# A change to a kernel

A Trainium2 kernel in Tile. Each change is traced through the code before it is run; then its result is given, and at the end why.

## The inputs

From the reference program:

~~~python
kernel_name = 'mk_seq_postln_d1_jaxref_r4_426656'
_drawn_inputs = setup_inputs
def setup_inputs(seed: int=0):
    np.random.seed(seed)
    _w = jnp.asarray
    def _L0_attn_setup():
        import jax, jax.numpy as jnp
        import numpy as np
        from jax import lax
        H = 16
        MB = 16
        LR = 1.0
        ROPE_BASE = 10000.0
        LN_EPS = 1e-05
        def _rotate_half(u):
            u1, u2 = jnp.split(u, 2, axis=-1)
            return jnp.concatenate([-u2, u1], axis=-1)
        key = jax.random.key(seed)
        ks = jax.random.split(key, 4)
        B, S, D = (4, 1024, 512)
        x = jax.random.normal(ks[0], (B, S, D), dtype=jnp.float32)
        scale = 1.0 / np.sqrt(D)
        Wk = jax.random.normal(ks[1], (D, D), dtype=jnp.float32) * scale
        Wv = jax.random.normal(ks[2], (D, D), dtype=jnp.float32) * scale
        Wo = jax.random.normal(ks[3], (D, D), dtype=jnp.float32) * scale
        ln_gamma = jnp.ones((D,), dtype=jnp.float32)
        ln_beta = jnp.zeros((D,), dtype=jnp.float32)
        return {'x': x, 'Wk': Wk, 'Wv': Wv, 'Wo': Wo, 'ln_gamma': ln_gamma, 'ln_beta': ln_beta}
    _L0_attn_in = _L0_attn_setup()
    def _L0_ffn_setup():
        import jax, jax.numpy as jnp
        import numpy as np
        H = 512
        E = 8
        TOPK = 2
        I_MOE = 256
        I_SH = 1024
        def _silu_and_mul(gu):
            g, u = jnp.split(gu, 2, axis=-1)
            return jax.nn.silu(g) * u
        key = jax.random.key(seed)
        ks = jax.random.split(key, 6)
        s = lambda *sh: 1.0 / np.sqrt(sh[-2])
        hidden_states = jax.random.normal(ks[0], (2, 256, H), dtype=jnp.float32)
        w_gate = jax.random.normal(ks[1], (H, E), dtype=jnp.float32) * (1.0 / np.sqrt(H))
        w_gate_up = jax.random.normal(ks[2], (E, H, 2 * I_MOE), dtype=jnp.float32) * (1.0 / np.sqrt(H))
        w_down = jax.random.normal(ks[3], (E, I_MOE, H), dtype=jnp.float32) * (1.0 / np.sqrt(I_MOE))
        w_sh_gate_up = jax.random.normal(ks[4], (H, 2 * I_SH), dtype=jnp.float32) * (1.0 / np.sqrt(H))
        w_sh_down = jax.random.normal(ks[5], (I_SH, H), dtype=jnp.float32) * (1.0 / np.sqrt(I_SH))
        return {'hidden_states': hidden_states, 'w_gate': w_gate, 'w_gate_up': w_gate_up, 'w_down': w_down, 'w_sh_gate_up': w_sh_gate_up, 'w_sh_down': w_sh_down}
    _L0_ffn_in = _L0_ffn_setup()
    _d = {'L0_attn_x': _L0_attn_in['x'], 'L0_attn_Wk': _L0_attn_in['Wk'], 'L0_attn_Wv': _L0_attn_in['Wv'], 'L0_attn_Wo': _L0_attn_in['Wo'], 'L0_attn_ln_gamma': _L0_attn_in['ln_gamma'], 'L0_attn_ln_beta': _L0_attn_in['ln_beta'], 'L0_ffn_w_gate': _L0_ffn_in['w_gate'], 'L0_ffn_w_gate_up': _L0_ffn_in['w_gate_up'], 'L0_ffn_w_down': _L0_ffn_in['w_down'], 'L0_ffn_w_sh_gate_up': _L0_ffn_in['w_sh_gate_up'], 'L0_ffn_w_sh_down': _L0_ffn_in['w_sh_down']}
    _x0 = _d['L0_attn_x']
    _d['L0_attn_x'] = jax.random.normal(jax.random.fold_in(jax.random.key(seed), 1), (4, 512, 512), dtype=_x0.dtype)
    del _x0
    return _d
def setup_inputs(seed=0):
    import zlib
    import numpy as np
    out = dict(_drawn_inputs(seed))
    spreads = {'L0_attn_ln_gamma': (1.0, 0.2), 'L0_attn_ln_beta': (0.0, 0.1)}
    factors = {}
    for name, (base, spread) in spreads.items():
        noise = np.random.default_rng([zlib.crc32(name.encode()), seed]).standard_normal(out[name].shape)
        drawn = base * np.exp(spread * noise) if base else spread * noise
        out[name] = jnp.asarray(drawn.astype(out[name].dtype))
    for name, factor in factors.items():
        out[name] = (out[name] * factor).astype(out[name].dtype)
    return out
~~~

## The kernel

This version passes the check below. Parts that the changes do not touch are left out, as marked.

~~~python
from contextlib import ExitStack
import numpy as np
import concourse.bass as bass
import concourse.tile as tile
from concourse import mybir
from concourse._compat import with_exitstack
from concourse.masks import make_identity
F32 = mybir.dt.float32
F16 = mybir.dt.float16
I32 = mybir.dt.int32
AF = mybir.ActivationFunctionType
ALU = mybir.AluOpType
AX = mybir.AxisListType
PSUM = bass.MemoryType.PSUM
DRAM = bass.MemoryType.DRAM
B, S, D, H, DH, MB = 4, 512, 512, 16, 32, 16
P = 128
NTOK = B * S
NT = NTOK // P
NK = D // P
NE = 8
NI = 256
NSH = 1024
WS = 64.0
LN_EPS = 1e-5
MAGIC = float(0x5F3759DF - (1 << 22))
NS = (2 * NTOK + NE * (P - 1)) // P
@with_exitstack
# ... lines 29 to 35 stand in the diff
    x1d = dram.tile([NTOK, D], F32, name="x1d")
    yd = dram.tile([NTOK, D], F32, name="yd")
    eod = dram.tile([NS * P, D], F32, name="eod")
    sm = ctx.enter_context(tc.tile_pool(name="sm", bufs=4))
    def pool(stack, name, bufs, **kw):
        return stack.enter_context(tc.tile_pool(name=name, bufs=bufs, **kw))
    pg = pool(ctx, "pg", 3, space=PSUM)
    rt = pool(ctx, "rt", 1)
    xr_ = pool(ctx, "xr", 2)
    shw = pool(ctx, "shw", 1)
    xtq = [None] * 4
    xtq[3] = pool(ctx, "xt3", 1)
    low = pool(ctx, "low", 1, side="right")
    xstk = [ExitStack() for _ in range(3)]
    for q in (2, 1, 0):
        xtq[q] = pool(xstk[q], f"xt{q}", 1, side="right")
    ident = const.tile([P, P], F32, name="ident")
    make_identity(nc, ident)
    att = ctx.enter_context(ExitStack())
    ac = pool(att, "ac", 1)
    wk = low.tile([P, NK, 2, D], F16, name="wk", tag="wa")
    wv = low.tile([P, NK, 2, D], F16, name="wv", tag="wb")
    wo = ac.tile([P, NK, 2, D], F16, name="wo")
    wld = att.enter_context(tc.tile_pool(name="wld", bufs=3))
    pw = att.enter_context(tc.tile_pool(name="pw", bufs=1, space=PSUM))
    pu = att.enter_context(tc.tile_pool(name="pu", bufs=1, space=PSUM))
    ld = att.enter_context(tc.tile_pool(name="ld", bufs=2))
    wrk = att.enter_context(tc.tile_pool(name="wrk", bufs=2))
    kv = att.enter_context(tc.tile_pool(name="kv", bufs=2))
    def split_w(pl, hi, lo, src, s=WS, t=None):
        if t is None:
            t = pl.tile([P, D], F32, name="wraw")
        SY.dma_start(t, src)
        A.activation(hi, t, AF.Copy, scale=s)
        V.scalar_tensor_tensor(lo, t, s, hi, ALU.mult, ALU.subtract)
        return t
    def prep_w(dst, src, k, scale, fold=None):
        return split_w(wld, dst[:, k, 0], dst[:, k, 1], src[:, k],
                       scale if fold is None else fold)
    def prod3(ps, lh, ll, w, k, first, last):
# ... lines 76 to 193 stand in the diff
        y = sm.tile([P, 1], F32, name="y")
        V.tensor_scalar(y.bitcast(I32), h.bitcast(I32), -0.5, MAGIC, ALU.mult, ALU.add)
        t = sm.tile([P, 1], F32, name="t")
        for i in range(3):
            V.tensor_tensor(t, y, y, ALU.mult)
            V.tensor_tensor(t, t, h, ALU.mult)
            if i < 2:
                V.scalar_tensor_tensor(y, t, 1.5, y, ALU.subtract, ALU.mult)
            else:
# ... lines 203 to 279 stand in the diff
    NF = NSH // P
    NH = NF // 2
    nsl = [0]
    sps = [pg, pg]
# ... lines 284 to 290 stand in the diff
            for k in range(NK):
# ... lines 292 to 309 stand in the diff
        def part(j, fs):
            cs = slice(j * P, (j + 1) * P)
            if j not in p_:
                p_[j] = sps[1].tile([P, D], F32, name="g")
            for f in fs:
                a = ahl[hf * NH + f]
                prod3(p_[j], a[:, 0, cs], a[:, 1, cs], wsd, hf * NH + f, f == 0, f == NH - 1)
        def finish(j):
            m = 4 * q + j
            if q >= 2:
                x1 = acc[m]
            else:
                x1 = xr_.tile([P, D], F32, name="x1r")
                SY.dma_start(x1, (yd if hf else x1d)[m * P:(m + 1) * P])
            with tc.high_priority():
                V.scalar_tensor_tensor(x1, p_[j], 1.0 / WS, x1, ALU.mult, ALU.add)
            if q >= 2 and hf:
                final_norm(m, x1)
            elif q < 2:
                SY.dma_start(yd[m * P:(m + 1) * P], x1)
        for j in range(4):
            if last and j < 2:
                part(j, range(NH - 1))
                if j == 0:
                    continue
                for jj in range(2):
                    part(jj, [NH - 1])
                    finish(jj)
                continue
            part(j, range(NH // 2))
            yield q, -1
            part(j, range(NH // 2, NH))
            finish(j)
            yield q, -1
    def shared(qs):
        pend = None
        for q in qs:
            ahl = {}
            for f in range(NF):
                yield from gate_up(q, f, ahl)
                if pend is not None:
                    yield from pend
                    pend = None
                if f % NH == NH - 1:
                    pend = down(q, f // NH, ahl)
        yield from pend
# ... lines 356 to 475 stand in the diff
    G.iota(iota_p, pattern=[[P, NT]], base=0, channel_multiplier=1,
           allow_small_or_imprecise_dtypes=True)
    iota_l = rt.tile([P, P], F32, name="iota_l")
    G.iota(iota_l, pattern=[[1, P]], base=0, channel_multiplier=0,
           allow_small_or_imprecise_dtypes=True)
    ones = rt.tile([P, P], F16, name="ones")
    G.memset(ones, 1.0)
    pidx = rt.tile([P, 1], F32, name="pidx")
    G.tensor_copy(pidx, iota_p[:, 0:1])
    tri = rt.tile([P, P], F16, name="tri")
    V.tensor_scalar(tri, iota_l, pidx, None, ALU.is_gt)
    NSP = 40
    TN = NT * NE
    w1 = rt.tile([P, NT], F32, name="w1")
    w2 = rt.tile([P, NT], F32, name="w2")
    s1 = rt.tile([P, NT], I32, name="s1")
    s2 = rt.tile([P, NT], I32, name="s2")
    inv = rt.tile([P, NSP], I32, name="inv")
    etile = rt.tile([P, NSP], I32, name="etile")
    def routing(fill):
        tmp_ = [0]
        def tmp(shape, dt=F32):
            tmp_[0] += 1
            return rtmp.tile(shape, dt, name=f"r{tmp_[0]}")
        def be(t):
            return t.rearrange("p (t o) -> p t o", o=1).to_broadcast([P, NT, NE])
        def bt(t, n=NT):
            return t.rearrange("p (o e) -> p o e", o=1).to_broadcast([P, n, t.shape[-1]])
        ie = iota_l[:, :NE]
        def onehot(l):
            mx = tmp([P, NT])
            V.tensor_reduce(mx, l, AX.X, ALU.max)
            eq = tmp([P, NT, NE])
            V.tensor_tensor(eq, l, be(mx), ALU.is_equal)
            V.scalar_tensor_tensor(eq, eq, -float(NE), bt(ie), ALU.mult, ALU.add)
            mn = tmp([P, NT])
            V.tensor_reduce(mn, eq, AX.X, ALU.min)
            V.tensor_tensor(eq, eq, be(mn), ALU.is_equal)
            return mx, eq
        m1, o1 = onehot(lg)
        l2 = tmp([P, NT, NE])
        V.scalar_tensor_tensor(l2, o1, -1e30, lg, ALU.mult, ALU.add)
        m2, o2 = onehot(l2)
        d = tmp([P, NT])
        V.tensor_tensor(d, m1, m2, ALU.subtract)
        A.activation(d, d, AF.Tanh, scale=0.5)
        V.tensor_scalar(w1, d, 0.5, 0.5, ALU.mult, ALU.add)
        V.tensor_scalar(w2, d, -0.5, 0.5, ALU.mult, ALU.add)
        mm = tmp([P, NT, NE], F16)
        V.tensor_tensor(mm, o1, o2, ALU.add)
        pump(fill, 5)
        rk = pr.tile([P, NT, NE], F32, name="g")
        PE.matmul(rk, tri, mm, start=True, stop=False, skip_group_check=True)
        for j in range(1, NT):
            PE.matmul(rk[:, j:], ones, mm[:, :NT - j], start=False, stop=(j == NT - 1),
                      skip_group_check=True)
        ct = pr.tile([P, NE], F32, name="g")
        for j in range(NT):
            PE.matmul(ct, ones, mm[:, j], start=(j == 0), stop=(j == NT - 1))
        ci = tmp([P, NE], I32)
        V.tensor_copy(ci, ct)
        V.tensor_scalar(ci, ci, P - 1, None, ALU.add)
        V.tensor_scalar(ci, ci, 7, None, ALU.arith_shift_right)
        cum = tmp([P, NE])
        V.tensor_copy(cum, ci)
        t8 = cum
        for sft in (1, 2, 4):
            n8 = tmp([P, NE])
            V.tensor_copy(n8[:, :sft], t8[:, :sft])
            V.tensor_tensor(n8[:, sft:], t8[:, sft:], t8[:, :NE - sft], ALU.add)
            t8 = n8
        base = tmp([P, NE])
        V.tensor_tensor(base, t8, cum, ALU.subtract)
        V.tensor_scalar(base, base, float(P), None, ALU.mult)
        le = tmp([P, NSP, NE])
        V.tensor_tensor(le, bt(t8, NSP),
                        iota_l[:, :NSP].rearrange("p (s o) -> p s o", o=1).to_broadcast([P, NSP, NE]),
                        ALU.is_le)
        ef = tmp([P, NSP])
        V.tensor_reduce(ef, le, AX.X, ALU.add)
        V.tensor_scalar(etile, ef, float(NE - 1), None, ALU.min)
        slot = tmp([P, NT, NE])
        V.tensor_tensor(slot, rk, bt(base), ALU.add)
        pi = pr.tile([P, NSP], F32, name="g")
        prod = tmp([P, NT, NE])
        pump(fill, 2)
        for ch, (o, si) in enumerate(((o1, s1), (o2, s2))):
            V.tensor_tensor(prod, o, slot, ALU.mult)
            sf = tmp([P, NT])
            V.tensor_reduce(sf, prod, AX.X, ALU.add)
            V.tensor_copy(si, sf)
            hi = tmp([P, NT], I32)
            V.tensor_scalar(hi, si, 7, None, ALU.arith_shift_right)
            hf = tmp([P, NT])
            V.tensor_copy(hf, hi)
            lf = tmp([P, NT])
            V.scalar_tensor_tensor(lf, hf, -float(P), sf, ALU.mult, ALU.add)
            for m in range(NT):
                if m % 4 == 0:
                    pump(fill, 2)
                ol = rtmp.tile([P, P], F16, name="ol", bufs=4)
                V.tensor_scalar(ol, iota_l, lf[:, m:m + 1], None, ALU.is_equal)
                oh = rtmp.tile([P, NSP], F16, name="oh", bufs=4)
                V.tensor_scalar(oh, iota_l[:, :NSP], hf[:, m:m + 1], iota_p[:, m:m + 1],
                                ALU.is_equal, ALU.mult)
                PE.matmul(pi, ol, oh, start=(ch == 0 and m == 0), stop=(ch == 1 and m == NT - 1))
        after.clear()
        after["V"] = V.tensor_copy(inv, pi)
    with tc.tile_pool(name="rtmp", bufs=1, side="right") as rtmp:
        routing(gsh)
    wstk = ExitStack()
    wex = pool(wstk, "wex", 1)
    NCH = NK + NI // P
    wea = wex.tile([P, NE, NCH, 2, D], F16, name="wea")
    slots = wea.rearrange("p e k h d -> p (e k) (h d)")
    AHEAD = 8
    with tc.tile_pool(name="wl2", bufs=2) as wl2, behind():
        for i in range(NE * NCH):
            e, k = divmod(i, NCH)
            t = None
            if i < NE * NCH - AHEAD:
                t = slots[:, NE * NCH - AHEAD + i % AHEAD].bitcast(F32)
            split_w(wl2, wea[:, e, k, 0], wea[:, e, k, 1],
                    wgu[e, :, k] if k < NK else wdn[e, :, k - NK], t=t)
    run_to(gsh, 1, 0)
    xstk[0].close()
    for _ in range(4):
        run_to(gsh, 1, NF - 1)
    xstk[1].close()
    regs = []
    rp_stk = ExitStack()
    rp = pool(rp_stk, "rp", 2, side="right")
    ex = {}
    def ex_load(s):
        if s % 8 == 0:
            _, r = nc.values_load_multi_w_load_instructions(
                etile[0:1, s:s + 8], engines=[mybir.EngineType.PE], min_val=0, max_val=NE - 1,
                skip_runtime_bounds_check_because="the minimum with NE - 1 bounds it")
            regs.extend(r)
        xg = rp.tile([P, D], F32, name="xg", bufs=4)
        G.indirect_dma_start(out=xg, out_offset=None, in_=x1d[:, :],
                             in_offset=bass.IndirectOffsetOnAxis(ap=inv[:, s:s + 1], axis=0))
        ex[s] = xg
    def ex_t(s):
        xg = ex[s]
        tp = pr.tile([P, NK, P], F32, name="g")
        for k in range(NK):
            PE.transpose(tp[:, k], xg[:, k * P:(k + 1) * P], ident)
        xh = rp.tile([P, 2, NK, P], F16, name="xgh")
        A.copy(xh[:, 0], tp)
        V.tensor_tensor(xh[:, 1], tp, xh[:, 0], ALU.subtract)
        ex[s] = xh
    def ex_up(s, part):
        e = bass.ds(regs[s], 1)
        if part == 0:
            ex[s] = (ex[s], pr.tile([P, 2 * NI], F32, name="g"))
        xh, gu = ex[s]
        for k in range(2 * part, 2 * part + 2):
            for i, (a, b) in enumerate(((0, 0), (0, 1), (1, 0))):
                PE.matmul(gu, xh[:, a, k], wea[:, e, k, b, :], start=(k == 0 and i == 0),
                          stop=(k == NK - 1 and i == 2))
        if part == 0:
            return
        sg = rp.tile([P, NI], F32, name="sge")
        A.activation(sg, gu[:, :NI], AF.Silu, scale=1.0 / WS)
        V.scalar_tensor_tensor(sg, gu[:, NI:], 1.0 / WS, sg, ALU.mult, ALU.mult)
        ex[s] = sg
    def ex_at(s):
        sg = ex[s]
        ta = pg.tile([P, 2, P], F32, name="g")
        for k in range(2):
            PE.transpose(ta[:, k], sg[:, k * P:(k + 1) * P], ident)
        ah = rp.tile([P, 2, 2, P], F16, name="ah")
        A.copy(ah[:, 0], ta)
        V.tensor_tensor(ah[:, 1], ta, ah[:, 0], ALU.subtract)
        ex[s] = ah
    def ex_dn(s):
        e = bass.ds(regs[s], 1)
        ah = ex.pop(s)
        eo = pg.tile([P, D], F32, name="g")
        for k in range(2):
            for i, (a, b) in enumerate(((0, 0), (0, 1), (1, 0))):
                PE.matmul(eo, ah[:, a, k], wea[:, e, NK + k, b, :], start=(k == 0 and i == 0),
                          stop=(k == 1 and i == 2))
        es = rp.tile([P, D], F32, name="es")
        A.activation(es, eo, AF.Copy, scale=1.0 / WS)
        SY.dma_start(eod[s * P:(s + 1) * P], es)
    def ok(s):
        return 0 <= s < NS
    g3 = shared([2, 3])
    for s in range(-4, NS + 1):
# ... lines 667 to 670 left out
        elif s == NS:
            pump(g3, 2)
# ... lines 673 to 676 left out
        elif s == NS:
            pump(g3, 2)
        if ok(s + 1):
            ex_t(s + 1)
        if s == 0:
            pump(gsh, 99)
        if ok(s - 1):
            ex_dn(s - 1)
    rp_stk.close()
    wstk.close()
    fin = pool(ctx, "fin", 4)
    def combine(m, y, src):
        e1 = fin.tile([P, D], F32, name="e1")
        G.indirect_dma_start(out=e1, out_offset=None, in_=eod[:, :],
                             in_offset=bass.IndirectOffsetOnAxis(ap=s1[:, m:m + 1], axis=0))
        e2 = fin.tile([P, D], F32, name="e2")
        G.indirect_dma_start(out=e2, out_offset=None, in_=eod[:, :],
                             in_offset=bass.IndirectOffsetOnAxis(ap=s2[:, m:m + 1], axis=0))
        SY.dma_start(y, src[m * P:(m + 1) * P])
        A.activation(e1, e1, AF.Copy, scale=w1[:, m:m + 1])
        V.scalar_tensor_tensor(e1, e2, w2[:, m:m + 1], e1, ALU.mult, ALU.add)
        G.tensor_tensor(y, e1, y, ALU.add)
    def final_norm(m, y):
        st = sm.tile([P, 6], F32, name="st")
        V.bn_stats(st, y)
        mv = sm.tile([P, 2], F32, name="mv")
        V.bn_aggr(mv, st)
        r = rstd(mv)
        nb = sm.tile([P, 1], F32, name="nb")
        V.tensor_scalar(nb, mv[:, 0:1], r, -1.0, ALU.mult, ALU.mult)
        A.activation(y, y, AF.Identity, scale=r, bias=nb)
        SY.dma_start(out[m * P:(m + 1) * P], y)
    for m in range(8, NT):
        acc[m] = fin.tile([P, D], F32, name=f"acc{m}", bufs=1)
        combine(m, acc[m], x1d)
# ... lines 712 to 731 left out
def layout(i):
    x = np.asarray(i["L0_attn_x"]).reshape(B, NT, 2, MB, D)
    xr = np.ascontiguousarray(x.transpose(1, 0, 3, 2, 4).reshape(NTOK, D))
    xT = np.ascontiguousarray(xr.reshape(NT, P, NK, P).transpose(0, 3, 2, 1))
# ... lines 736 to 766 left out
~~~

## The check

Each version is built for the chip and then run in the instruction-level simulator with its race detector on. The run must end, and the outputs must be finite and agree with the reference within bounds. A version can fail by a data race, a semaphore race, a deadlock, NaN or inf, wrong values, a read of memory that it has not written, or a refusal by the build. The simulator fills memory that was never written with NaN and refuses most reads of bytes that still belong to an earlier tile. Tile gives a tile its slot at its first write; tiles of one tag take their slots in the order in which the code first writes them, while other ready work may be reordered; a deadlock over slots is found when the kernel is built.

## Change 1, to the kernel above

~~~diff
--- before.py
+++ after.py
@@ -29,7 +29,10 @@
 def fused(ctx, tc, x, xT, wkT, wvT, woT, gamma, beta, cosT, sinT, wg, wgu, wdn,
           shg, shd, out, dbg=None):
     nc = tc.nc
-    ctx.enter_context(tc.manual_schedule(engines={mybir.EngineType.PE}))
+    ET = mybir.EngineType
+    pinned = ctx.enter_context(ExitStack())
+    pinned.enter_context(tc.manual_schedule(
+        engines={ET.PE, ET.DVE, ET.Activation, ET.Pool, ET.SP}))
     V, A, G, PE, SY = nc.vector, nc.scalar, nc.gpsimd, nc.tensor, nc.sync
     const = ctx.enter_context(tc.tile_pool(name="const", bufs=1))
     dram = ctx.enter_context(tc.tile_pool(name="dram", bufs=1, space=DRAM))
@@ -76,118 +79,254 @@
         PE.matmul(ps, lh, w[:, k, 0], start=first, stop=False)
         PE.matmul(ps, lh, w[:, k, 1], start=False, stop=False)
         PE.matmul(ps, ll, w[:, k, 0], start=False, stop=last)
-    kT, kn, vs, vfs = {}, {}, {}, {}
-    pj = {}
-    def load_x(m, eng=G):
-        xt = ld.tile([P, NK, P], F32, name="xt")
-        SY.dma_start(xt, xT[m])
-        xh = wrk.tile([P, NK, P], F16, name="xh")
-        A.copy(xh, xt)
-        xl = wrk.tile([P, NK, P], F16, name="xl")
-        eng.tensor_tensor(xl, xt, xh, ALU.subtract)
-        pj[m] = [xh, xl, None, None]
-    def proj_k(m, part):
-        st = pj[m]
-        if part == 0:
-            st[2] = pg.tile([P, D], F32, name="g")
-        kp = st[2]
-        for k in range(2 * part, 2 * part + 2):
-            prod3(kp, st[0][:, k], st[1][:, k], wk, k, k == 0, k == NK - 1)
-        if part == 0:
-            return
-        kp3 = kp.rearrange("p (h d) -> p h d", d=DH)
-        t1 = wrk.tile([P, H, DH], F32, name="t1")
-        t2 = wrk.tile([P, H, DH], F32, name="t2", bufs=1)
+    ev = []
+    def at(t, fn, *a):
+        ev.append((t, len(ev), fn, a))
+    def run_events():
+        for _, _, fn, a in sorted(ev, key=lambda e: e[:2]):
+            fn(*a)
+        ev.clear()
+    S = [dict() for _ in range(NT)]
+    PER = 16.15
+    C1 = 1.0 / WS
+    def tile_events(m, o):
+        d = S[m]
+        def load():
+            d["xt"] = ld.tile([P, NK, P], F32, name="xt")
+            SY.dma_start(d["xt"], xT[m])
+        def xh():
+            d["xh"] = wrk.tile([P, NK, P], F16, name="xh")
+            A.copy(d["xh"], d["xt"])
+        def xl():
+            d["xl"] = wrk.tile([P, NK, P], F16, name="xl")
+            (V if m == 0 else G).tensor_tensor(d["xl"], d["xt"], d["xh"], ALU.subtract)
+        def k_mm(part):
+            if part == 0:
+                d["kp"] = pg.tile([P, D], F32, name="g")
+            for k in range(2 * part, 2 * part + 2):
+                prod3(d["kp"], d["xh"][:, k], d["xl"][:, k], wk, k, k == 0, k == NK - 1)
+        def v_mm(part):
+            if part == 0:
+                d["vp"] = pg.tile([P, D], F32, name="g")
+            for k in range(2 * part, 2 * part + 2):
+                prod3(d["vp"], d["xh"][:, k], d["xl"][:, k], wv, k, k == 0, k == NK - 1)
         hf = DH // 2
-        V.tensor_tensor(t1, kp3, cosb[:, m:m + 1].to_broadcast([P, H, DH]), ALU.mult)
-        V.tensor_tensor(t2[:, :, :hf], kp3[:, :, hf:],
-                        sinb[:, m:m + 1, :hf].to_broadcast([P, H, hf]), ALU.mult)
-        V.tensor_tensor(t2[:, :, hf:], kp3[:, :, :hf],
-                        sinb[:, m:m + 1, hf:].to_broadcast([P, H, hf]), ALU.mult)
-        kf = t1.rearrange("p h d -> p (h d)")
-        G.tensor_tensor(kf, kf, t2.rearrange("p h d -> p (h d)"), ALU.add)
-        khl = wrk.tile([P, 2, D], F16, name="khl")
-        A.copy(khl[:, 0], kf)
-        G.tensor_tensor(khl[:, 1], kf, khl[:, 0], ALU.subtract)
-        st[3] = (kf, khl)
-    def proj_v(m):
-        st = pj[m]
-        vp = pg.tile([P, D], F32, name="g")
-        for k in range(NK):
-            prod3(vp, st[0][:, k], st[1][:, k], wv, k, k == 0, k == NK - 1)
-        vf = kv.tile([P, D], F32, name="vf", bufs=3)
-        A.activation(vf, vp, AF.Copy, scale=1.0 / WS)
-        vh = kv.tile([P, 2, D], F16, name="vh")
-        A.copy(vh[:, 0], vf)
-        G.tensor_tensor(vh[:, 1], vf, vh[:, 0], ALU.subtract)
-        vs[m], vfs[m] = vh, vf
-    def k_t(m):
-        kf, khl = pj[m][3]
-        k2 = kv.tile([P, 2, 2, D], F16, name="k2")
-        for c in range(2):
-            for u in range(2):
-                SY.dma_start(k2[u:P:2, c], khl[c:P:2])
-        tp = pg.tile([P, NK, P], F32, name="g")
-        for k in range(NK):
-            PE.transpose(tp[:, k], kf[:, k * P:(k + 1) * P], ident)
-        kt2 = kv.tile([P, 2, NK, P], F32, name="kt2")
-        tpv = tp.rearrange("p k (j c) -> p k j c", c=2)
-        for c in range(2):
-            A.activation(kt2[:, c].rearrange("p k (j u) -> p k j u", u=2),
+        def rope1():
+            d["t1"] = wrk.tile([P, H, DH], F32, name="t1")
+            kp3 = d["kp"].rearrange("p (h d) -> p h d", d=DH)
+            V.tensor_tensor(d["t1"], kp3, cosb[:, m:m + 1].to_broadcast([P, H, DH]), ALU.mult)
+        def rope2(i):
+            if i == 0:
+                d["t2"] = wrk.tile([P, H, DH], F32, name="t2", bufs=1)
+            kp3 = d["kp"].rearrange("p (h d) -> p h d", d=DH)
+            a, b = slice(i * hf, (i + 1) * hf), slice((1 - i) * hf, (2 - i) * hf)
+            V.tensor_tensor(d["t2"][:, :, a], kp3[:, :, b],
+                            sinb[:, m:m + 1, a].to_broadcast([P, H, hf]), ALU.mult)
+        def kadd():
+            d["kf"] = d["t1"].rearrange("p h d -> p (h d)")
+            G.tensor_tensor(d["kf"], d["kf"], d["t2"].rearrange("p h d -> p (h d)"), ALU.add)
+        def khi():
+            d["khl"] = wrk.tile([P, 2, D], F16, name="khl")
+            A.copy(d["khl"][:, 0], d["kf"])
+        def klo():
+            G.tensor_tensor(d["khl"][:, 1], d["kf"], d["khl"][:, 0], ALU.subtract)
+        def kdup():
+            d["k2"] = kv.tile([P, 2, 2, D], F16, name="k2")
+            for c in range(2):
+                for u in range(2):
+                    SY.dma_start(d["k2"][u:P:2, c], d["khl"][c:P:2])
+        def ktr():
+            d["tp"] = pg.tile([P, NK, P], F32, name="g")
+            for k in range(NK):
+                PE.transpose(d["tp"][:, k], d["kf"][:, k * P:(k + 1) * P], ident)
+        def kt2(c):
+            if c == 0:
+                d["kt2"] = kv.tile([P, 2, NK, P], F32, name="kt2")
+            tpv = d["tp"].rearrange("p k (j c) -> p k j c", c=2)
+            A.activation(d["kt2"][:, c].rearrange("p k (j u) -> p k j u", u=2),
                          tpv[:, :, :, c:c + 1].to_broadcast([P, NK, P // 2, 2]),
                          AF.Copy, scale=-1.0)
-        kT[m], kn[m] = kt2, k2
-    zt = {}
-    ups = {}
-    def ch_v(m, c):
-        with tc.high_priority():
-            up = pu.tile([P, D], F32, name="up")
-            ups[m, c] = up
-            PE.matmul(up, dup[c], vs[m][:, 0], start=True, stop=False, skip_group_check=True)
-            PE.matmul(up, dup[c], vs[m][:, 1], start=False, stop=False, skip_group_check=True)
-    xxs = {}
-    after = {}
-    def behind():
-        st = ExitStack()
-        for i in after.values():
-            st.enter_context(tc.issue_after(i.ins))
-        return st
-    def ch_u(m, c):
-        up, kt2 = ups[m, c], kT[m]
-        with tc.high_priority():
+        def vfull():
+            d["vf"] = kv.tile([P, D], F32, name="vf", bufs=3)
+            A.activation(d["vf"], d["vp"], AF.Copy, scale=C1)
+        def vhi():
+            d["vh"] = kv.tile([P, 2, D], F16, name="vh")
+            A.copy(d["vh"][:, 0], d["vf"])
+        def vlo():
+            G.tensor_tensor(d["vh"][:, 1], d["vf"], d["vh"][:, 0], ALU.subtract)
+        def ch_v(c):
+            d["up"] = pu.tile([P, D], F32, name="up")
+            for hl in range(2):
+                PE.matmul(d["up"], dup[c], d["vh"][:, hl], start=(hl == 0), stop=False,
+                          skip_group_check=True)
+        def ch_u(c):
             for g in range(NK):
                 for b in range(B):
-                    PE.matmul(up[32 * b:32 * b + 32, g * P:(g + 1) * P],
-                              kt2[:, c, g, 32 * b:32 * b + 32], wbd[:, b, g],
+                    PE.matmul(d["up"][32 * b:32 * b + 32, g * P:(g + 1) * P],
+                              d["kt2"][:, c, g, 32 * b:32 * b + 32], wbd[:, b, g],
                               start=False, stop=(g == NK - 1), tile_position=(0, 32 * b),
                               skip_group_check=True)
-            uh = wrk.tile([P, D], F16, name="uh")
-            after["A"] = A.copy(uh, up)
-            xx = wrk.tile([P, D], F16, name="xx")
-            after["V"] = V.scalar_tensor_tensor(xx, uh, nodd, up, ALU.mult, ALU.add)
-            xxs[m, c] = xx
-        z = vfs[m]
-        zt[m] = z
-        V.scalar_tensor_tensor(z, up, nmask[c], z, ALU.mult, ALU.add)
-    def ch_g(m, c):
-        xx, k2 = xxs[m, c], kn[m]
-        with tc.high_priority():
+        def ch_uh():
+            d["uh"] = wrk.tile([P, D], F16, name="uh")
+            A.copy(d["uh"], d["up"])
+        def ch_x():
+            d["xx"] = wrk.tile([P, D], F16, name="xx")
+            V.scalar_tensor_tensor(d["xx"], d["uh"], nodd, d["up"], ALU.mult, ALU.add)
+        def ch_z(c):
+            V.scalar_tensor_tensor(d["vf"], d["up"], nmask[c], d["vf"], ALU.mult, ALU.add)
+        def ch_g(c):
             for hl in range(2):
                 for g in range(NK):
                     for b in range(B):
                         r = slice(32 * b, 32 * b + 32)
                         q = slice(g * P, (g + 1) * P)
-                        PE.matmul(wps[:, b, g], k2[r, c, hl, q], xx[r, q],
+                        PE.matmul(wps[:, b, g], d["k2"][r, c, hl, q], d["xx"][r, q],
                                   start=False, stop=(hl == 1), tile_position=(32 * b, 0),
                                   skip_group_check=True)
-            for i in range(4):
-                r = slice(32 * i, 32 * i + 32)
-                dst = wbd[r].rearrange("p b k q -> p (b k) q")[:, :, r]
-                src = wps[r].rearrange("p b k q -> p (b k) q")[:, :, r]
-                if i != 1:
-                    A.activation(dst, src, AF.Copy, scale=2.0 / (MB * DH))
-                else:
-                    V.tensor_scalar(dst, src, 2.0 / (MB * DH), None, ALU.mult)
+        def ch_w(i, eng):
+            r = slice(32 * i, 32 * i + 32)
+            dst = wbd[r].rearrange("p b k q -> p (b k) q")[:, :, r]
+            src = wps[r].rearrange("p b k q -> p (b k) q")[:, :, r]
+            if eng is A:
+                A.activation(dst, src, AF.Copy, scale=2.0 / (MB * DH))
+            else:
+                V.tensor_scalar(dst, src, 2.0 / (MB * DH), None, ALU.mult)
+        def ztr():
+            d["tp"] = pg.tile([P, NK, P], F32, name="g")
+            for k in range(NK):
+                PE.transpose(d["tp"][:, k], d["zn"][:, k * P:(k + 1) * P], ident)
+        def zhi():
+            d["zh"] = wrk.tile([P, NK, P], F16, name="zh")
+            A.copy(d["zh"], d["tp"])
+        def zlo():
+            d["zl"] = wrk.tile([P, NK, P], F16, name="zl")
+            V.tensor_tensor(d["zl"], d["tp"], d["zh"], ALU.subtract)
+        def xload():
+            d["xn"] = ld.tile([P, D], F32, name="xn")
+            SY.dma_start(d["xn"], x[m * P:(m + 1) * P])
+        def xbias():
+            d["xb"] = wrk.tile([P, D], F32, name="xb")
+            G.tensor_tensor(d["xb"], d["xn"], bo, ALU.add)
+        def wo_mm(part):
+            if part == 0:
+                d["op"] = pg.tile([P, D], F32, name="g")
+            for k in range(2 * part, 2 * part + 2):
+                prod3(d["op"], d["zh"][:, k], d["zl"][:, k], wo, k, k == 0, k == NK - 1)
+        def resid():
+            V.scalar_tensor_tensor(d["xb"], d["op"], C1, d["xb"], ALU.mult, ALU.add)
+        def zn_tile():
+            d["zn"] = wrk.tile([P, D], F32, name="zn")
+            return d["zn"]
+        def store():
+            SY.dma_start(x1d[m * P:(m + 1) * P], d["xb"])
+            if dbg is not None:
+                SY.dma_start(dbg[m * P:(m + 1) * P], d["xb"])
+        qt, j = divmod(m, 4)
+        cs = slice(j * P, (j + 1) * P)
+        def xtr():
+            if j == 0:
+                XT[qt] = xtq[qt].tile([P, NK, 2, 4 * P], F16, name="xt1")
+            d["tp"] = pg.tile([P, NK, P], F32, name="g")
+            for k in range(NK):
+                PE.transpose(d["tp"][:, k], d["xb"][:, k * P:(k + 1) * P], ident)
+        def xthi():
+            A.copy(XT[qt][:, :, 0, cs], d["tp"])
+        def xtlo():
+            V.tensor_tensor(XT[qt][:, :, 1, cs], d["tp"], XT[qt][:, :, 0, cs], ALU.subtract)
+        def lg_mm():
+            d["lp"] = pg.tile([P, NE], F32, name="g")
+            for k in range(NK):
+                prod3(d["lp"], XT[qt][:, k, 0, cs], XT[qt][:, k, 1, cs], wgs, k,
+                      k == 0, k == NK - 1)
+        def lg_out():
+            A.activation(lg[:, m], d["lp"], AF.Copy, scale=C1)
+        at(o - 30.0, load)
+        at(o - 20.3, xh)
+        at(o - 19.8, xl)
+        at(o - 17.4, k_mm, 0)
+        at(o - 15.0, k_mm, 1)
+        at(o - 12.9, rope1)
+        at(o - 12.3, rope2, 0)
+        at(o - 12.0, rope2, 1)
+        at(o - 11.6, kadd)
+        at(o - 9.6, khi)
+        at(o - 9.0, klo)
+        at(o - 7.9, kdup)
+        at(o - 10.7, v_mm, 0)
+        at(o - 9.4, v_mm, 1)
+        at(o - 8.0, vfull)
+        at(o - 7.5, vhi)
+        at(o - 7.0, vlo)
+        at(o - 6.97, ktr)
+        at(o - 6.3, kt2, 0)
+        at(o - 5.8, kt2, 1)
+        for c, t0 in ((0, o), (1, o + 8.0)):
+            at(t0 - 3.0, ch_v, c)
+            at(t0, ch_u, c)
+            at(t0 + 1.35, ch_uh)
+            at(t0 + 1.95, ch_x)
+            at(t0 + 2.61, ch_z, c)
+            if m < NT - 1 or c == 0:
+                at(t0 + 3.2, ch_g, c)
+                at(t0 + 5.15, ch_w, 0, A)
+                at(t0 + 5.16, ch_w, 1, V)
+                at(t0 + 5.65, ch_w, 2, A)
+                at(t0 + 6.1, ch_w, 3, A)
+        e = (NT - 1) * PER
+        late = {NT - 3: dict(xtr=e + 11.8, lg=e + 14.9),
+                NT - 2: dict(wa=e + 9.3, wb=e + 10.5, re=e + 12.0, l2=e + 14.9, xtr=e + 19.6, lg=e + 27.0),
+                NT - 1: dict(l1=e + 11.35, ztr=e + 15.0, zh=e + 15.5, zl=e + 16.0, xb=e + 12.0,
+                             wa=e + 17.5, wb=e + 18.8, re=e + 20.3, l2=e + 21.0, xtr=e + 25.0,
+                             lg=e + 27.5)}.get(m, {})
+        tm = dict(l1=o + 13.9, ztr=o + 18.6, zh=o + 19.25, zl=o + 20.7, xb=o + 26.4, wa=o + 25.7,
+                  wb=o + 29.7, re=o + 31.3, l2=o + 38.0, xtr=o + 43.2, lg=o + 51.4)
+        tm.update(late)
+        norm(tm["l1"], lambda: d["vf"], zn_tile)
+        at(tm["ztr"], ztr)
+        at(tm["zh"], zhi)
+        at(tm["zl"], zlo)
+        at(o + 10.0, xload)
+        at(tm["xb"], xbias)
+        at(tm["wa"], wo_mm, 0)
+        at(tm["wb"], wo_mm, 1)
+        at(tm["re"], resid)
+        norm(tm["l2"], lambda: d["xb"], lambda: d["xb"])
+        at(tm["l2"] + 3.3, store)
+        at(tm["xtr"], xtr)
+        at(tm["xtr"] + 0.6, xthi)
+        at(tm["xtr"] + 1.1, xtlo)
+        at(tm["lg"], lg_mm)
+        at(tm["lg"] + 0.4, lg_out)
+    def norm(t, src, dst):
+        w = {}
+        def stats():
+            st = sm.tile([P, 6], F32, name="st")
+            V.bn_stats(st, src())
+            w["mv"] = sm.tile([P, 2], F32, name="mv")
+            V.bn_aggr(w["mv"], st)
+        def seed():
+            w["h"] = sm.tile([P, 1], F32, name="h")
+            V.tensor_scalar(w["h"], w["mv"][:, 1:2], LN_EPS, 0.5, ALU.add, ALU.mult)
+            w["y"] = sm.tile([P, 1], F32, name="y")
+            V.tensor_scalar(w["y"].bitcast(I32), w["h"].bitcast(I32), -0.5, MAGIC,
+                            ALU.mult, ALU.add)
+            w["t"] = sm.tile([P, 1], F32, name="t")
+        def step(i):
+            h, y, t_ = w["h"], w["y"], w["t"]
+            V.tensor_tensor(t_, y, y, ALU.mult)
+            V.tensor_tensor(t_, t_, h, ALU.mult)
+            if i < 2:
+                V.scalar_tensor_tensor(y, t_, 1.5, y, ALU.subtract, ALU.mult)
+            else:
+                V.tensor_scalar(t_, t_, -1.0, 1.5, ALU.mult, ALU.add)
+                V.tensor_tensor(y, y, t_, ALU.mult)
+        def apply():
+            V.tensor_scalar(dst(), src(), w["mv"][:, 0:1], w["y"], ALU.subtract, ALU.mult)
+        at(t, stats)
+        at(t + 0.75, seed)
+        for i in range(3):
+            at(t + 1.15 + 0.5 * i, step, i)
+        at(t + 2.9, apply)
     def rstd(mv):
         h = sm.tile([P, 1], F32, name="h")
         V.tensor_scalar(h, mv[:, 1:2], LN_EPS, 0.5, ALU.add, ALU.mult)
@@ -203,77 +342,26 @@
                 V.tensor_scalar(t, t, -1.0, 1.5, ALU.mult, ALU.add)
                 V.tensor_tensor(y, y, t, ALU.mult)
         return y
-    def norm(dst, src):
-        st = sm.tile([P, 6], F32, name="st")
-        V.bn_stats(st, src)
-        mv = sm.tile([P, 2], F32, name="mv")
-        V.bn_aggr(mv, st)
-        y = rstd(mv)
-        V.tensor_scalar(dst, src, mv[:, 0:1], y, ALU.subtract, ALU.mult)
-    def transpose_hl(src, hi, lo):
-        tp = pg.tile([P, NK, P], F32, name="g")
-        for k in range(NK):
-            PE.transpose(tp[:, k], src[:, k * P:(k + 1) * P], ident)
-        A.copy(hi, tp)
-        V.tensor_tensor(lo, tp, hi, ALU.subtract)
-    ps_ = {}
-    def ln1(m):
-        zn = wrk.tile([P, D], F32, name="zn")
-        norm(zn, zt[m])
-        ps_[m] = [zn]
-    def z_t(m):
-        zh = wrk.tile([P, NK, P], F16, name="zh")
-        zl = wrk.tile([P, NK, P], F16, name="zl")
-        transpose_hl(ps_[m][0], zh, zl)
-        xn = ld.tile([P, D], F32, name="xn")
-        SY.dma_start(xn, x[m * P:(m + 1) * P])
-        xb = wrk.tile([P, D], F32, name="xb")
-        G.tensor_tensor(xb, xn, bo, ALU.add)
-        ps_[m] = [zh, zl, xb, None]
-    def wo_mm(m, part):
-        st = ps_[m]
-        if part == 0:
-            st[3] = pg.tile([P, D], F32, name="g")
-        zh, zl, xb, op = st
-        for k in range(2 * part, 2 * part + 2):
-            prod3(op, zh[:, k], zl[:, k], wo, k, k == 0, k == NK - 1)
-        if part == 0:
-            return
-        V.scalar_tensor_tensor(xb, op, 1.0 / WS, xb, ALU.mult, ALU.add)
-        norm(xb, xb)
-        SY.dma_start(x1d[m * P:(m + 1) * P], xb)
-        if dbg is not None:
-            SY.dma_start(dbg[m * P:(m + 1) * P], xb)
-    def x1_t(m):
-        x1 = ps_[m][2]
-        q, j = divmod(m, 4)
-        if j == 0:
-            XT[q] = xtq[q].tile([P, NK, 2, 4 * P], F16, name="xt1")
-        cs = slice(j * P, (j + 1) * P)
-        transpose_hl(x1, XT[q][:, :, 0, cs], XT[q][:, :, 1, cs])
-    def logits(m):
-        q, j = divmod(m, 4)
-        cs = slice(j * P, (j + 1) * P)
-        lp = pg.tile([P, NE], F32, name="g")
-        for k in range(NK):
-            prod3(lp, XT[q][:, k, 0, cs], XT[q][:, k, 1, cs], wgs, k, k == 0, k == NK - 1)
-        A.activation(lg[:, m], lp, AF.Copy, scale=1.0 / WS)
+    after = {}
+    def behind():
+        st = ExitStack()
+        for i in after.values():
+            st.enter_context(tc.issue_after(i.ins))
+        return st
     XT = [None] * 4
     lg = rt.tile([P, NT, NE], F32, name="lg")
     wgs = ac.tile([P, NK, 2, NE], F16, name="wgs")
     wgr = ac.tile([P, NK, NE], F32, name="wgr")
-    SY.dma_start(wgr, wg)
-    A.activation(wgs[:, :, 0], wgr, AF.Copy, scale=WS)
-    V.scalar_tensor_tensor(wgs[:, :, 1], wgr, WS, wgs[:, :, 0], ALU.mult, ALU.subtract)
     wsg = shw.tile([P, NK, 2, 2 * NSH], F16, name="wsg")
     wsd = shw.tile([P, NSH // P, 2, D], F16, name="wsd")
-    def prep_shared(i):
+    def prep_shared(i, t):
         if i < 16:
             k, j = divmod(i, 4)
             cs = slice(j * D, (j + 1) * D)
-            split_w(wld, wsg[:, k, 0, cs], wsg[:, k, 1, cs], shg[:, k, cs])
+            hi, lo, src = wsg[:, k, 0, cs], wsg[:, k, 1, cs], shg[:, k, cs]
         else:
-            split_w(wld, wsd[:, i - 16, 0], wsd[:, i - 16, 1], shd[:, i - 16])
+            hi, lo, src = wsd[:, i - 16, 0], wsd[:, i - 16, 1], shd[:, i - 16]
+        at(t, split_w, wld, hi, lo, src)
     def pump(gen, n):
         for _ in range(n):
             next(gen, None)
@@ -284,7 +372,7 @@
     acc = {}
     def gate_up(q, f, ahl):
         xt = XT[q]
-        ps = []
+        sg = sh_["b"][:, f % 2]
         for half in range(2):
             p_ = sps[0].tile([P, 4 * P], F32, name="g")
             fs = slice(half * NSH + f * P, half * NSH + (f + 1) * P)
@@ -292,18 +380,19 @@
                 for i, (a, b) in enumerate(((0, 0), (0, 1), (1, 0))):
                     PE.matmul(p_, wsg[:, k, a, fs], xt[:, k, b],
                               start=(k == 0 and i == 0), stop=(k == NK - 1 and i == 2))
-                if k % 2:
+                if k == 1:
                     yield q, f
-            ps.append(p_)
-        sg = shb[:, f % 2]
-        a = ring[nsl[0] % 5]
-        nsl[0] += 1
-        with tc.high_priority():
-            A.activation(sg, ps[0], AF.Silu, scale=1.0 / WS)
-            V.scalar_tensor_tensor(sg, ps[1], 1.0 / WS, sg, ALU.mult, ALU.mult)
-            A.copy(a[:, 0], sg)
-            (V if q >= 2 else G).tensor_tensor(a[:, 1], sg, a[:, 0], ALU.subtract)
-        ahl[f] = a
+            with tc.high_priority():
+                if half == 0:
+                    A.activation(sg, p_, AF.Silu, scale=1.0 / WS)
+                else:
+                    a = ring[nsl[0] % 5]
+                    nsl[0] += 1
+                    V.scalar_tensor_tensor(sg, p_, 1.0 / WS, sg, ALU.mult, ALU.mult)
+                    A.copy(a[:, 0], sg)
+                    (V if q >= 2 else G).tensor_tensor(a[:, 1], sg, a[:, 0], ALU.subtract)
+                    ahl[f] = a
+            yield q, f
     def down(q, hf, ahl):
         last = q == 3 and hf == 1
         p_ = {}
@@ -356,120 +445,91 @@
     def run_to(gen, q, f):
         while next(gen) != (q, f):
             pass
-    load_x(0, V)
-    for k in range(NK):
-        prep_w(wk, wkT, k, WS)
+    def prep4(dst, src):
+        for k in range(NK):
+            prep_w(dst, src, k, WS)
     cosb = ac.tile([P, NT, DH], F32, name="cosb")
-    SY.dma_start(cosb, cosT)
     sinb = ac.tile([P, NT, DH], F32, name="sinb")
-    SY.dma_start(sinb, sinT)
-    proj_k(0, 0)
-    proj_k(0, 1)
-    for k in range(NK):
-        prep_w(wv, wvT, k, WS)
-    load_x(1)
-    proj_v(0)
     ident16 = const.tile([P, P], F16, name="ident16")
-    V.tensor_copy(ident16, ident)
-    pair = ident.rearrange("p (j u) -> p j u", u=2)
     nodd = const.tile([P, 1], F32, name="nodd")
-    V.tensor_reduce(nodd, pair[:, :, 1], AX.X, ALU.add, negate=True)
     nevn = const.tile([P, 1], F32, name="nevn")
-    V.tensor_scalar(nevn, nodd, -1.0, -1.0, ALU.mult, ALU.add)
     nmask = (nevn, nodd)
-    dup = []
-    for c in range(2):
-        t = const.tile([P, P // 2, 2], F16, name=f"dup{c}")
-        V.tensor_copy(t, pair[:, :, c:c + 1].to_broadcast([P, P // 2, 2]))
-        dup.append(t.rearrange("p j u -> p (j u)"))
+    dup_ = [const.tile([P, P // 2, 2], F16, name=f"dup{c}") for c in range(2)]
+    dup = [t.rearrange("p j u -> p (j u)") for t in dup_]
     wbd = ac.tile([P, B, NK, P], F32, name="wbd")
-    for b in range(B):
-        V.tensor_copy(wbd[:, b], ident.rearrange("p (k q) -> p k q", k=1).to_broadcast([P, NK, P]))
     cid = ac.tile([P, NK, P], F16, name="cid")
-    V.tensor_scalar(cid, ident.rearrange("p (k q) -> p k q", k=1).to_broadcast([P, NK, P]),
-                    float(MB * DH // 2), None, ALU.mult)
     wps = pw.tile([P, B, NK, P], F32, name="wps")
-    for b in range(B):
-        PE.matmul(wps[:, b], ident16, cid, start=True, stop=True, skip_group_check=True)
-    k_t(0)
-    proj_k(1, 0)
-    ch_v(0, 0)
     gam = ac.tile([P, NK], F32, name="gam")
-    SY.dma_start(gam, gamma)
     gam64 = ac.tile([P, NK], F32, name="gam64")
-    V.tensor_scalar(gam64, gam, WS, None, ALU.mult)
     bet = ac.tile([P, NK], F32, name="bet")
-    SY.dma_start(bet, beta)
     bo = ac.tile([P, D], F32, name="bo")
     ball = ac.tile([P, NK, P], F32, name="ball")
-    V.tensor_copy(ball, bet.rearrange("p (k o) -> p k o", o=1).to_broadcast([P, NK, P]))
+    def load_tables():
+        SY.dma_start(cosb, cosT)
+        SY.dma_start(sinb, sinT)
+    def setup():
+        idk = ident.rearrange("p (k q) -> p k q", k=1).to_broadcast([P, NK, P])
+        V.tensor_copy(ident16, ident)
+        V.tensor_scalar(cid, idk, float(MB * DH // 2), None, ALU.mult)
+        pair = ident.rearrange("p (j u) -> p j u", u=2)
+        V.tensor_reduce(nodd, pair[:, :, 1], AX.X, ALU.add, negate=True)
+        V.tensor_scalar(nevn, nodd, -1.0, -1.0, ALU.mult, ALU.add)
+        for c in range(2):
+            V.tensor_copy(dup_[c], pair[:, :, c:c + 1].to_broadcast([P, P // 2, 2]))
+        for b in range(B):
+            V.tensor_copy(wbd[:, b], idk)
+    def init_w():
+        for b in range(B):
+            PE.matmul(wps[:, b], ident16, cid, start=True, stop=True, skip_group_check=True)
+    wraw = {}
+    def prep_wo(k):
+        if k == 0:
+            SY.dma_start(gam, gamma)
+            SY.dma_start(bet, beta)
+            V.tensor_scalar(gam64, gam, WS, None, ALU.mult)
+            V.tensor_copy(ball, bet.rearrange("p (k o) -> p k o", o=1).to_broadcast([P, NK, P]))
+        wraw[k] = prep_w(wo, woT, k, None, gam64[:, k:k + 1])
     def bias():
         bp = pg.tile([P, D], F32, name="g")
         for k in range(NK):
-            wraw = prep_w(wo, woT, k, None, gam64[:, k:k + 1])
-            PE.matmul(bp, ball[:, k], wraw, start=(k == 0), stop=(k == NK - 1))
+            PE.matmul(bp, ball[:, k], wraw[k], start=(k == 0), stop=(k == NK - 1))
         A.copy(bo, bp)
-    gsh = None
+    def prep_router():
+        SY.dma_start(wgr, wg)
+        A.activation(wgs[:, :, 0], wgr, AF.Copy, scale=WS)
+        V.scalar_tensor_tensor(wgs[:, :, 1], wgr, WS, wgs[:, :, 0], ALU.mult, ALU.subtract)
+    end = (NT - 1) * PER
     for m in range(NT):
-        if m + 2 < NT:
-            load_x(m + 2)
-        ch_u(m, 0)
-        if m + 1 < NT:
-            proj_k(m + 1, 1)
-        else:
-            pump(gsh, 1)
-        if m >= 1:
-            z_t(m - 1)
-        if m >= 3:
-            logits(m - 3)
-        ch_g(m, 0)
-        ch_v(m, 1)
-        if m + 1 < NT:
-            proj_v(m + 1)
-        else:
-            pump(gsh, 2)
-        ch_u(m, 1)
-        ln1(m)
-        if m + 1 < NT:
-            k_t(m + 1)
-        if m >= 1:
-            wo_mm(m - 1, 0)
-        if m >= 2:
-            x1_t(m - 2)
-        if m + 1 < NT:
-            ch_g(m, 1)
-            ch_v(m + 1, 0)
-        if m == 0:
-            bias()
-        if m >= 1:
-            wo_mm(m - 1, 1)
-        if m + 2 < NT:
-            proj_k(m + 2, 0)
-        elif gsh is None:
+        tile_events(m, m * PER)
+    at(-19.5, prep4, wk, wkT)
+    at(-19.4, load_tables)
+    at(-14.0, prep4, wv, wvT)
+    at(-11.0, setup)
+    at(-4.0, init_w)
+    for k in range(NK):
+        at(5.9 + 0.1 * k, prep_wo, k)
+    at(9.8, bias)
+    at(24.0, prep_router)
+    for i in range(24):
+        prep_shared(i, PER * (2 + i // 2) + (7.2, 8.7)[i % 2])
+    sh_ = {}
+    def pump_shared(first=False):
+        if first:
             sha = low.tile([P, 4, 2, 4 * P], F16, name="sha", tag="wa")
-            shb = low.tile([P, 4, 4 * P], F32, name="shb", tag="wb")
-            ring = [sha[:, i] for i in range(4)]
-            ring.append(shb[:, 2].bitcast(F16).rearrange("p (a n) -> p a n", a=2))
-            gsh = shared([0, 1])
-            pump(gsh, 1)
-        if 2 <= m < 14:
-            with behind():
-                prep_shared(2 * (m - 2))
-                prep_shared(2 * (m - 2) + 1)
-    m = NT - 1
-    pump(gsh, 3)
-    logits(m - 2)
-    x1_t(m - 1)
-    z_t(m)
-    pump(gsh, 2)
-    wo_mm(m, 0)
-    wo_mm(m, 1)
-    logits(m - 1)
-    pump(gsh, 5)
-    x1_t(m)
-    pump(gsh, 2)
-    logits(m)
+            sh_["b"] = low.tile([P, 4, 4 * P], F32, name="shb", tag="wb")
+            ring.extend(sha[:, i] for i in range(4))
+            ring.append(sh_["b"][:, 2].bitcast(F16).rearrange("p (a n) -> p a n", a=2))
+            sh_["g"] = shared([0, 1])
+        next(sh_["g"])
+    ring = []
+    at(end - 1.25, pump_shared, True)
+    for t in (1.3, 5.5, 6.8, 12.3, 13.6, 15.5, 16.2, 20.2, 21.5, 22.8, 24.1, 26.0):
+        at(end + t, pump_shared)
+    run_events()
+    gsh = sh_["g"]
     att.close()
+    pinned.close()
+    pinned.enter_context(tc.manual_schedule(engines={ET.PE}))
     pr = pool(ctx, "pr", 5, space=PSUM)
     sps[0] = pr
     iota_p = rt.tile([P, NT], F32, name="iota_p")
~~~

### Trace

1. Hunks in order.
- Scheduling: `manual_schedule` now names PE, DVE, Activation, Pool and SP, held by `pinned`.
- Attention functions become `tile_events(m, o)`. Closures are queued with `at(t, ...)`, sorted by `(t, insertion)` and run once. Tags touched: `xt`, `xn`, `xh`, `xl`, `t1`, `t2`, `khl`, `uh`, `xx`, `zh`, `zl`, `xb`, `zn`, `k2`, `kt2`, `vf`, `vh`, `up`, `xt1`, and `g` in `pg`.
- `norm` becomes timed steps over `st`, `mv`, `h`, `y`, `t`.
- `prep_shared` queues `split_w` (tag `wraw`, bufs 3).
- `gate_up` evacuates each half at once and moves its yields.
- Setup work moves into `setup`, `init_w`, `prep_wo`, `bias`, `prep_router`; `bias` reads `wraw[k]` later than before.
- Shared pumps become 13 events; `pinned` is closed and only PE is pinned again.

2. Does each value exist, under its name, before its reader? For m=0 (o=0): load -30, `xh` -20.3, `xl` -19.8, `wk` -19.5, tables -19.4, `k_mm` -17.4/-15, `rope1` -12.9, `rope2` -12.3/-12, `kadd` -11.6, `setup` -11, `v_mm` -10.7/-9.4 after `wv` at -14, `khi` -9.6, `vfull` -8, `kdup` -7.9, `vlo` -7, `ktr` -6.97, `kt2` -6.3/-5.8, `init_w` -4, `ch_v` -3, `ch_u` 0. `wbd`, `dup`, `ident16` and `nodd` come from `setup`. `wo` is written at 5.9 to 6.2 and first used at 25.7; `bo` at 9.8, used at 26.4; `wgs` at 24, used at 51.4. The key `tp` is reused by `ktr`, `ztr` and `xtr`, but each one's copies run before the next. Order holds.

3. Last trips, with e = 242.25.
- m=13: `l2` from e+5.7, apply e+8.6, `xtr` e+11.8, `xtlo` e+12.9, `lg` e+14.9.
- m=14: `xb` e+10.25, `wo_mm` e+9.3/10.5, resid e+12, `l2` e+14.9, apply e+17.8, `xtr` e+19.6, `xtlo` e+20.7, `lg` e+27.
- m=15: `ch_z` c=1 e+10.61, `l1` e+11.35, apply e+14.25, `ztr` e+15, `zl` e+16, `wo_mm` e+17.5/18.8, resid e+20.3 after `xb` e+12, `l2` e+21, apply e+23.9, `xtr` e+25, `xtlo` e+26.1, `lg` e+27.5.
Each producer precedes its consumer.

4. With queues pinned, can a new tile's first write sit ahead of an old tile's last access?
- `t2` (bufs 1): o-12.3 to o-11.6, next o+3.85.
- `up` (bufs 1): o-3 to o+2.61, then o+5 to o+10.61, then o+13.15.
- `k2`: o-7.9 to o+11.2, two tiles later o+24.4. `vf` (3 slots): o-8 to o+16.8, reused o+40.45.
- `xb`: o+26.4 to o+43.2, reused o+58.7. The tight case is the end: m=15 takes m=13's slot at e+12.0, whose last reader `xtr` is at e+11.8.
- `xn`: the m=15 load at e+10 takes m=13's slot, read at e-5.9.
All release in time.

5. `g`, three slots. Modulo 16.15, lifetimes are kp [-1.25, 4.15], ztr [2.45, 4.55], lp [2.95, 3.35], vp [5.45, 8.15], tp [9.18, 10.35], op [9.55, 15.15], xtr [10.9, 12.0]. At most three are live, and rotating in order also works (the next ztr at 18.6 takes op's slot, freed at 15.15).
At the end, shared halves occupy [e-1.25, 1.3], [5.5, 6.8], [12.3, 13.6], [15.5, 16.2], [20.2, 21.5], [22.8, 24.1], and one opens at 26.0. The fullest point is e+20.2: op15 (to 20.3), xtr14 (to 20.7) and the half, which is three. PSUM is `wps` 4 banks, `up` 1, `pg` 3: eight. This closes.

6. `wraw` has three slots, yet `wraw[k] = prep_w(...)` keeps four for `bias` at 9.8. The fourth DMA (6.2, on SP) needs slot 0, whose last reader is `PE.matmul(bp, ball[:, k], wraw[k], ...)` with k=0. Is that a cycle? SP stalls, and behind it A and V stall on the k=3 split. The PE queue before bias k=0 holds `v_mm` of m=1 (5.45, 6.75), `ch_u(1)` of m=0 (8.0) and `ktr` of m=1 (9.18).
- `v_mm` needs `xh`/`xl`, made at -4.15/-3.65.
- `ch_u` needs `ch_w` at 5.15 to 6.1. The last is on A at 6.1, ahead of the k=3 split at 6.2.
- `ktr` needs `kadd` at 4.55 on Pool, whose `rope2` ends at 4.15 on V.
- `tp` takes m=0's `tp` slot (free from -5.8); `bp` takes m=1's kp slot, last read at 4.15. The vp of m=1, whose A copy at 8.15 is stuck, is not needed.
- Bias k=0 needs `wraw[0]` and `ball` (5.9).
So PE reaches it without anything behind the stall, slot 0 is released, and SP, A and V resume; k=3 then has its data. This is a stall, not a cycle, provided pinning orders each engine's own queue. `engines={...}` reads that way; a single total order over engines would hang here, and the text does not settle that.

7. Numerics and operands. `init_w` opens each `wps` bank with `start=True`, and `ch_g` accumulates with `start=False`; the Trainium skill's PSUM page says such a matmul adds where bits are set, and each `init_w` matmul covers its whole bank. `ch_v` opens `up` for each c, and `ch_u` only adds. Pool operations (`kadd`, `klo`, `vlo`, `xbias`) use SBUF only, as that page requires. Each V operation takes at most one PSUM tensor (for example `kp3`, `up`, `tp` or `op`). `ch_w` puts V on quadrant 1 and A on the others, and Tile orders same-bank pairs. No fault appears.

8. `gate_up`: yields remain four per f (k==1 and the end, per half). 13 event pumps plus routing's 5+2+16 give 36; the first `(1, 0)` is yield 41 (28 through f=4 and the first `down`, 12 for f=5..7, then one). `run_to(gsh, 1, 0)` still finds it, and four `(1, 7)` yields remain for the next loop. `ring` is filled at the first pump, before use at the fourth. `sha` is first written at e+6.8, after `wk`'s last read at e-15; `shb` at e+1.3, after `wv`'s at e-9.4. The last `prep_shared` is at 218.65, ahead of the first pump at 241. The f=4 ring entry is the fifth, and the pending `down` drains before f=5 reuses entry 0.

9. Names and closing. `S` now shadows the constant inside `fused`; no printed line of `fused` uses it as 512. `after` is filled in `routing` before the later `behind()`. `att.close()` follows `run_events()`, so `wgs` and `wo` have been read. The half left open at the 13th pump lives in `pg`, which stays open; the next half comes from `pr`, built where `pw` and `pu` were. No left-out line decides these points.

10. Weighing. The riskiest new access is the late read of `wraw[0]` with four tiles on three slots. It closes because `at(t0 + 6.1, ch_w, 3, A)` stands ahead of the k=3 split and nothing PE needs before bias lies behind the stall. The second is `xb` at e+12.0 against `xtr` at e+11.8, in the right order. Forecast: the version passes; a hang over slots is the main remaining risk.

Verdict before the run: it passes the check (chance of passing: 77 in 100).

### Result

The version passed the check.

## Why change 1 passed

A near version deadlocked:

~~~text
DeadlockException: Deadlock detected!
Tile x1r_4956 (needed by I-4957, InstDMACopy from kernel.py::411) is waiting for a slot of tag 'x1r' (without tag= or offset=, a tile's tag is its name) of pool 'xr' (bufs=2); all of that tag's slots are held by x1r_4882, x1r_4919.
Tile g_4583 (needed by I-4584, InstMatmult from kernel.py::231) is waiting for a slot of tag 'g' (without tag= or offset=, a tile's tag is its name) of pool 'pg' (bufs=3); all of that tag's slots are held by g_4486, g_4538, g_4568.
If the tiles on a line above must be live at the same time, raise bufs= for their tag or give some of them another tag.
  line 822, in kernel: with tile.TileContext(nc) as tc:
~~~

From that version to this one:

~~~diff
--- before.py
+++ after.py
@@ -373,5 +373,5 @@
     def gate_up(q, f, ahl):
         xt = XT[q]
-        ps = []
+        sg = sh_["b"][:, f % 2]
         for half in range(2):
             p_ = sps[0].tile([P, 4 * P], F32, name="g")
@@ -381,16 +381,17 @@
                     PE.matmul(p_, wsg[:, k, a, fs], xt[:, k, b],
                               start=(k == 0 and i == 0), stop=(k == NK - 1 and i == 2))
-                if k % 2:
+                if k == 1:
                     yield q, f
-            ps.append(p_)
-        sg = sh_["b"][:, f % 2]
-        a = ring[nsl[0] % 5]
-        nsl[0] += 1
-        with tc.high_priority():
-            A.activation(sg, ps[0], AF.Silu, scale=1.0 / WS)
-            V.scalar_tensor_tensor(sg, ps[1], 1.0 / WS, sg, ALU.mult, ALU.mult)
-            A.copy(a[:, 0], sg)
-            (V if q >= 2 else G).tensor_tensor(a[:, 1], sg, a[:, 0], ALU.subtract)
-        ahl[f] = a
+            with tc.high_priority():
+                if half == 0:
+                    A.activation(sg, p_, AF.Silu, scale=1.0 / WS)
+                else:
+                    a = ring[nsl[0] % 5]
+                    nsl[0] += 1
+                    V.scalar_tensor_tensor(sg, p_, 1.0 / WS, sg, ALU.mult, ALU.mult)
+                    A.copy(a[:, 0], sg)
+                    (V if q >= 2 else G).tensor_tensor(a[:, 1], sg, a[:, 0], ALU.subtract)
+                    ahl[f] = a
+            yield q, f
     def down(q, hf, ahl):
         last = q == 3 and hf == 1
~~~

The tightest place is slot pressure on tag `g` in `pg` (three slots) at the end of the attention phase, with all five queues pinned. With `end` as zero, `xtr` of m=14 stands at 19.6, while `op` of m=15 is held from 17.5 until `resid` at 20.3. This version runs `A.activation(sg, p_, AF.Silu, scale=1.0 / WS)` before the last yield of half 0, and the DVE multiply before that of half 1. Both halves of f=1 are therefore drained by the pumps at 13.6 and 16.2, and `xtr` finds a free slot.

The near version kept both in `ps` and drained them only on the next pump, at 20.2. Its message has an InstMatmult, which by line count (231, from the hunk headers) is `xtr`'s transpose, waiting for `g` with all three slots held: by the event order, the two halves of f=1 and `op` of m=15.

By the code, the cycle is as follows. `xthi` of m=14, also at 20.2, was queued earlier, so it precedes the Silu on ACT and waits for `xtr`. The DVE multiply waits for that Silu and stands ahead of `resid`. No holder can be released. The `x1r` wait is likely downstream.

The rule comes from the message (all of the tag's slots held) and from the event order in the code.

On a chip. No chip run of this version is shown, and a pass in the simulator leaves that open.

The trace in hindsight. Step 5 decided it: halves occupying "[12.3, 13.6], [15.5, 16.2]" and three live at 20.2 recount correctly. It did not spell out the ACT tie at 20.2 between `xthi` and the pump, which makes a held half a cycle and not a stall. Step 10 ranked `wraw` and `xb` as the riskiest; the near run shows that `g` was tighter. The pass settles step 6's doubt about a single total order over engines only so far: this build did not hang. Step 6 rested there on a guess about `engines={...}`. Step 9 set the left-out lines aside.

To carry over. When a change pins all engine queues, check at each first write to a full tag whether at least one holder's releasing instruction stands ahead, on its own queue, of anything that waits for the new tile, directly or through another engine's queue, and does not itself wait for it in that way. Resolve equal event times by insertion order.
